# A change to a kernel

A Trainium2 kernel in raw Bass. Each change is traced through the code before it is run; then its result is given, and at the end why.

## The inputs

From the reference program:

~~~python
kernel_name = 'mk_flamingo_gated_d4_seqx_r8_b4f111'
~~~

The reference program's inputs, by name, type and shape:

~~~text
x: float32 [16, 128, 128]
ctx_1024: float32 [16, 128, 128]
mask_BxS2_bk0: bool [16, 128]
mask_Bx1xSxS2_ik1: int32 [16, 1, 128, 128]
mask_Bx1x1xS2_ik0: int32 [16, 1, 1, 128]
g_xattn: float32 [4]
g_ffn: float32 [4]
L0_xattn_ln_x_g: float32 [128]
L0_xattn_ln_x_b: float32 [128]
L0_xattn_ln_l_g: float32 [128]
L0_xattn_ln_l_b: float32 [128]
L0_xattn_q_gamma: float32 [64]
L0_xattn_k_gamma: float32 [64]
L0_xattn_W_q: float32 [128, 128]
L0_xattn_W_kv: float32 [128, 256]
L0_xattn_W_out: float32 [128, 128]
L0_xattn_b_out: float32 [128]
L0_ffn_gate_weight: float32 [16, 128]
L0_ffn_expert_up: float32 [16, 128, 64]
L0_ffn_expert_down: float32 [16, 64, 128]
L0_ffn_shared_up: float32 [128, 256]
L0_ffn_shared_down: float32 [256, 128]
L1_xattn_Wq: float32 [128, 1024]
L1_xattn_Wk: float32 [128, 1024]
L1_xattn_Wv: float32 [128, 1024]
L1_xattn_Wo: float32 [1024, 128]
L1_xattn_bo: float32 [128]
L1_ffn_W_fc: float32 [512, 128]
L1_ffn_b_fc: float32 [512]
L1_ffn_A_fc: float32 [16, 128]
L1_ffn_B_fc: float32 [512, 16]
L1_ffn_W_proj: float32 [128, 512]
L1_ffn_b_proj: float32 [128]
L1_ffn_A_proj: float32 [16, 512]
L1_ffn_B_proj: float32 [128, 16]
L2_xattn_Wq: float32 [128, 128]
L2_xattn_bq: float32 [128]
L2_xattn_Wk: float32 [128, 128]
L2_xattn_bk: float32 [128]
L2_xattn_Wv: float32 [128, 128]
L2_xattn_bv: float32 [128]
L2_xattn_Wo: float32 [128, 128]
L2_xattn_bo: float32 [128]
L2_ffn_gate_w: float32 [8, 128]
L2_ffn_expert_w: float32 [8, 128, 128]
L2_ffn_expert_b: float32 [8, 128]
L2_ffn_combine_w: float32 [128, 128]
L3_xattn_wq: float32 [128, 128]
L3_xattn_bq: float32 [128]
L3_xattn_wk: float32 [128, 128]
L3_xattn_bk: float32 [128]
L3_xattn_wv: float32 [128, 128]
L3_xattn_bv: float32 [128]
L3_xattn_wo: float32 [128, 128]
L3_xattn_bo: float32 [128]
L3_ffn_gate_weight: float32 [32, 128]
L3_ffn_e_score_correction_bias: float32 [32]
L3_ffn_experts_gate_up: float32 [32, 128, 128]
L3_ffn_experts_down: float32 [32, 128, 64]
L3_ffn_shared_gate_w: float32 [128, 128]
L3_ffn_shared_up_w: float32 [128, 128]
L3_ffn_shared_down_w: float32 [128, 128]
~~~

## The kernel

This version passes the check below. Parts that the changes do not touch are left out, as marked.

~~~python
import concourse.bass as bass
from concourse import mybir
from contextlib import ExitStack
F32 = mybir.dt.float32
BF16 = mybir.dt.bfloat16
I32 = mybir.dt.int32
U8 = mybir.dt.uint8
ALU = mybir.AluOpType
ACT = mybir.ActivationFunctionType
AX = mybir.AxisListType
P = 128
NB = 16
T = NB * P
GB = 4
NG = NB // GB
GT = GB * P
# ... lines 17 to 31 left out
class Kernel:
    def __init__(self, nc, ctx, dram, out):
        self.nc, self.ctx, self.dram, self.out = nc, ctx, dram, out
        self.psum = ctx.enter_context(nc.psum_tensor("psum", [P, 8, 512], F32))
        self.bank = [self.psum[:, i, :] for i in range(8)]
        sb = self.sb
        self.x = sb("x", [P, T])
        self.xnt = sb("xnt", [P, T])
        self.ctx_tok = sb("ctx_tok", [P, T])
        self.ctxt = sb("ctxt", [P, T])
        self.big = [sb(f"big{i}", [P, T]) for i in range(3)]
        self.negb = sb("negb", [P, T])
# ... lines 44 to 51 left out
        self.pick = sb("pick", [P, 8, P], BF16)
# ... lines 53 to 60 left out
        self.mv = sb("mv", [P, NB * 2])
# ... lines 62 to 71 left out
    def sb(self, name, shape, dt=F32):
        return self.ctx.enter_context(self.nc.sbuf_tensor(name, shape, dt))
    def sem(self, name):
        one = self.nc.alloc_semaphore(name)
# ... lines 76 to 78 left out
        self.own, made = [], []
# ... lines 80 to 106 left out
        for one in self.own:
# ... lines 108 to 110 left out
    def turned_masks(self):
        spare = self.mask2[:, :].bitcast(BF16)
# ... lines 113 to 115 left out
        for g, to in enumerate(self.turned_masks()[1:], 1):
# ... lines 117 to 119 left out
    def full_mask_rows(self, b, g):
        mask = self.turned_masks()[g]
        for r in range(4):
            of, to = slice(32 * r, 32 * r + 32), (r + g) % 4
# ... lines 124 to 148 left out
    def __init__(self, tensor, scalar, vector, gpsimd, sync, ready, added=None, over=None):
        self.tensor, self.scalar, self.vector, self.gpsimd, self.sync = tensor, scalar, vector, gpsimd, sync
        self.ready, self.added, self.over = ready, added, over
def in_turn(programs):
    for n, one in enumerate(programs):
# ... lines 154 to 161 left out
    def __init__(self, k, at=0):
        self.k, self.at = k, at
# ... lines 164 to 191 left out
def place_weights(k):
    for n, width in WEIGHTS.items():
        k.w[n] = {"g3": k.ctx_tok, "u3": k.big[1]}.get(n) or k.sb("w_" + n, [P, width])
# ... lines 195 to 198 left out
    k.loaded = {n: k.sem(n + "_loaded") for n in ("x", "second_x", "ctx", "second_ctx", "first", "mask", "xt", "ctxt", "rows")}
def first_loads(k, sp):
    d, half = k.dram, T // 2
# ... lines 202 to 206 left out
    sp.dma_start(k.mask0[:, :], d["mask0"]).then_inc(k.loaded["mask"], 16)
    sp.dma_start(k.ctx_tok[:, 0:half], d["ctx"][:, 0:half]).then_inc(k.loaded["ctx"], 16)
    sp.dma_start(k.ctx_tok[:, half:T], d["ctx"][:, half:T]).then_inc(k.loaded["second_ctx"], 16)
    sp.dma_start(k.xnt[:, :], d["xt"]).then_inc(k.loaded["xt"], 16)
    sp.dma_start(k.ctxt[:, :], d["ctxt"]).then_inc(k.loaded["ctxt"], 16)
    sp.dma_start(k.rows[:, :], d["rows"]).then_inc(k.loaded["rows"], 16)
    sp.dma_start(k.w["wo0"][:, :], d["wo0"]).then_inc(k.loaded["rows"], 16)
def constants(k, pool, made):
    pool.memset(k.ident[:, :], 0.0).then_inc(made, 1)
    pool.memset(k.headmask8[:, :], 1.0).then_inc(made, 1)
    pool.memset(k.ones8[:, :, :], 0.0).then_inc(made, 1)
    pool.memset(k.minus_half[:, :], -0.5)
    pool.wait_ge(made, 3)
    pool.affine_select(out=k.ident[:, :], in_=k.ident[:, :], compare_op=ALU.not_equal, fill=1.0,
                       base=0, pattern=[[-1, P]], channel_multiplier=1).then_inc(made, 1)
    m = k.headmask8[:, :]
    pool.affine_select(out=m, in_=m, compare_op=ALU.is_ge, fill=0.0, base=0, pattern=[[-8, 16]],
                       channel_multiplier=1).then_inc(made, 1)
    pool.wait_ge(made, 5)
    pool.affine_select(out=m, in_=m, compare_op=ALU.is_ge, fill=0.0, base=7, pattern=[[8, 16]],
                       channel_multiplier=-1).then_inc(made, 1)
# ... lines 228 to 230 left out
class NormalisedTail:
    def __init__(self, k, a, S, out, per):
        self.k, self.S, self.out, self.per = k, S, out, per
        self.xn = a.take(2 * P * per, "p (n c) -> p n c", n=2)
        self.mv = k.mv[:, :].rearrange("p (b two) -> p b two", two=2)
        self.var, self.r, self.t, self.nr, self.nm = (k.rstd[:, n * NB:(n + 1) * NB] for n in range(5))
        self.links = 0
    def link(self, pool, ins):
# ... lines 239 to 248 stand in the diff
        self.link(pool, pool.tensor_tensor(t, t, var, ALU.mult))
# ... lines 250 to 256 stand in the diff
        if n >= 2:
            act.wait_ge(S["turned"], n - 1)
        for i in range(self.per):
# ... lines 260 to 265 stand in the diff
        pe.wait_ge(S["normed"], n + 1)
        if n:
            pe.wait_ge(S["kept"], n)
        for i in range(self.per):
            mm = pe.transpose(self.out(n)[:, i * P:(i + 1) * P], self.xn[:, n % 2, i * P:(i + 1) * P],
                              self.k.ident[:, :])
        mm.then_inc(S["turned"], 1)
    def keep(self, act, n):
        S, w = self.S, self.per * P
        act.wait_ge(S["turned"], n + 1)
        act.activation(self.k.xnt[:, n * w:(n + 1) * w], self.out(n)[:, 0:w], ACT.Copy)\
           .then_inc(S["kept"], 1)
def latent_attention(k):
    nc, bank, psum = k.nc, k.bank, k.psum
# ... lines 280 to 283 left out
    own_w, other_w = a.take(384), a.take(256)
    own_b, other_b = a.take(384), a.take(256)
    bn = a.take(2 * NB * 6, "p (n c) -> p n c", c=6)
    var, std, root, t, far = (a.take(2 * NB) for _ in range(5))
    sq = a.take(2 * 384, "p (n c) -> p n c", n=2)
    sums, norm, nt = (a.take(6 * NB) for _ in range(3))
    qt = a.take(2 * P, "p (n c) -> p n c", n=2)
    kt = a.take(2 * 256, "p (n c) -> p n c", n=2)
    prob = a.take(2 * 512, "p (n c) -> p n c", n=2)
    probt = a.take(2 * 512, "p (n c) -> p n c", n=2)
    nmax, shift, rsum, rinv = (a.take(4, "p (n h) -> p n h", n=2) for _ in range(4))
    ot = a.take(2 * P, "p (n c) -> p n c", n=2)
    bn_new = a.take(6)
    wq, wkv, wo = (k.w[n] for n in ("wq0", "wkv0", "wo0"))
    mask = k.negb[0:1, :].bitcast(BF16)[:, 0:(NB + 1) * P].rearrange("p (b c) -> p b c", c=P)
# ... lines 299 to 311 stand in the diff
    def sync(sp):
        first_loads(k, sp)
        load_weights(k, sp, [0, 1, 2, 3])
        yield
        yield
    def tensor(pe):
        def weights():
            pe.wait_ge(S["gained"], 6)
            pe.wait_ge(S["made"], 1)
# ... lines 321 to 323 left out
                pe.matmul(bank[2][:, c * P:(c + 1) * P], shifts[:, 0, :], w, start=True, stop=True)
            pe.matmul(bank[3][:, 0:256], shifts[:, 1, :], wkv[:, :], start=True, stop=True).then_inc(S["centred"], 1)
        def project(n):
            of = slice(n * P, (n + 1) * P)
# ... lines 328 to 343 stand in the diff
                pe.wait_ge(S["tq"], n)
# ... lines 345 to 415 stand in the diff
            act.wait_ge(k.loaded["first"], 48)
            act.wait_ge(S["ident"], 6)
            for at, w, gain in ((0, wkv[:, P:2 * P], "ln_l_g"), (P, wq[:, :], "ln_l_g"), (2 * P, wkv[:, 0:P], "ln_l_g"),
                                (3 * P, wkv[:, :], "ln_x_g")):
                act.activation(gained[:, at:at + w.shape[1]], w, ACT.Copy, scale=k.col(gain)).then_inc(S["gained"], 1)
            for n, name in enumerate(("ln_l_b", "ln_x_b")):
                act.activation(shifts[:, n, :], k.ident[:, :], ACT.Identity, scale=0.0, bias=k.col(name))\
                   .then_inc(S["gained"], 1)
            act.wait_ge(S["centred"], 1)
            act.activation(own_w, bank[0][:, 0:384], ACT.Copy).then_inc(S["set"], 1)
            act.activation(other_w, bank[1][:, 0:256], ACT.Copy).then_inc(S["set"], 1)
            act.wait_ge(S["centred"], 2)
            act.activation(own_b, bank[2][:, 0:384], ACT.Copy).then_inc(S["set"], 1)
            act.activation(other_b, bank[3][:, 0:256], ACT.Copy).then_inc(S["set"], 1)
        def square(n):
            act.wait_ge(S["put"], n + 1)
            if n >= 2:
                act.wait_ge(S["sum"], n - 1)
            act.activation(sq[:, n % 2, :], slot(n)[:, 128:512], ACT.Square).then_inc(S["sq"], 1)
        def exponential(n):
            act.wait_ge(S["shift"], n + 1)
            if n >= 2:
# ... lines 438 to 444 stand in the diff
        def keep_weights(n):
            act.wait_ge(S["pturn"], n + 1)
            if n >= 2:
                act.wait_ge(S["pv"], n - 1)
            act.activation(probt[:, n % 2, :], bank[6][:, :], ACT.Copy).then_inc(S["pt"], 1)
        def keep_turned(n):
            act.wait_ge(S["turn"], n + 1)
            if n == 0:
                act.wait_ge(S["fixed"], 1)
            if n >= 2:
                act.wait_ge(S["score"], n - 1)
            act.activation(qt[:, n % 2, :], bank[3][:, 0:P], ACT.Copy, scale=k.col("q_gamma"))
            act.activation(kt[:, n % 2, :], bank[3][:, P:3 * P], ACT.Copy).then_inc(S["tq"], 1)
        def keep_gathered(n):
# ... lines 459 to 461 left out
            act.activation(ot[:, n % 2, :], bank[7][:, 0:P], ACT.Copy).then_inc(S["o"], 1)
        weights()
        act.wait_ge(k.loaded["mask"], 16)
        act.wait_ge(S["mask"], 2)
        act.activation(mask[:, 0:NB, :].rearrange("p b c -> p (b c)"), k.mask0[:, :], ACT.Identity, scale=-MASKED,
                       bias=k.floor[0:1, :]).then_inc(S["mask"], 1)
        act.wait_ge(S["stats"], 7)
        act.activation(std, var, ACT.Sqrt).then_inc(S["rooted"], 1)
        act.wait_ge(k.loaded["rows"], 32)
# ... lines 471 to 494 stand in the diff
        def link(ins):
            stats[0] += 1
            ins.then_inc(S["stats"], 1)
            dve.wait_ge(S["stats"], stats[0])
        def masks():
            dve.wait_ge(S["ident"], 6)
            dve.tensor_scalar(centre, k.ident[:, :], 1.0 / P, None, ALU.subtract).then_inc(S["made"], 1)
            dve.tensor_reduce(k.headmask4[:, :], k.headmask8[:, :].rearrange("p (g i) -> p i g", g=4), AX.X,
                              ALU.add).then_inc(S["made"], 1)
            dve.tensor_reduce(k.pick8[:, :], k.ident[:, :].rearrange("p (m j) -> p j m", j=8), AX.X, ALU.add)\
               .then_inc(S["made"], 1)
            dve.wait_ge(S["made"], 3)
            dve.tensor_copy(k.pick[:, :, :], k.pick8[:, :].unsqueeze(2).broadcast_to([P, 8, P])).then_inc(S["made"], 1)
        def roots():
            for n in range(2 * NB):
                if n % 8 == 0:
                    dve.wait_ge(k.loaded[("x", "second_x", "ctx", "second_ctx")[n // 8]], 16)
                src, b = (k.x, k.ctx_tok)[n // NB], n % NB
                ins = dve.bn_stats(bn[:, n, :], src[:, b * P:(b + 1) * P])
            link(ins)
# ... lines 515 to 523 left out
            link(dve.reciprocal(root, std))
            link(dve.tensor_tensor(t, root, root, ALU.mult))
            link(dve.tensor_tensor(t, t, var, ALU.mult))
            link(dve.tensor_scalar(t, t, -0.5, 1.5, ALU.mult, ALU.add))
            link(dve.tensor_tensor(root, root, t, ALU.mult))
        def gated():
# ... lines 530 to 533 left out
            dve.tensor_scalar(wo[:, :], wo[:, :], k.gate[:, 0:1], None, ALU.mult)
            for name in ("bq2", "bq3"):
                dve.tensor_scalar(k.col(name), k.col(name), 8.0 ** -0.5, None, ALU.mult)
            dve.scalar_tensor_tensor(out=k.col("q_gamma"), in0=k.col("q_gamma"), scalar=0.125, in1=k.col("k_gamma"),
                                     op0=ALU.mult, op1=ALU.mult).then_inc(S["fixed"], 1)
        def put(n):
            dve.wait_ge(S["proj"], n + 1)
            if n == 0:
# ... lines 542 to 550 stand in the diff
            dve.wait_ge(S["sq"], n + 1)
            dve.tensor_reduce(sums[:, 6 * n:6 * n + 6], sq[:, n % 2, :].rearrange("p (h c) -> p h c", c=64), AX.X,
# ... lines 553 to 559 stand in the diff
            dve.tensor_tensor(shift[:, n % 2, :], nmax[:, n % 2, :], norm[:, 6 * n:6 * n + 2], ALU.mult)\
               .then_inc(S["shift"], 1)
        def total(n):
            dve.wait_ge(S["exp"], n + 1)
            dve.reciprocal(rinv[:, n % 2, :], rsum[:, n % 2, :]).then_inc(S["inv"], 1)
        def residual_of(n):
            xb = k.x[:, n * P:(n + 1) * P]
            if n % GB == 0:
# ... lines 568 to 577 stand in the diff
            dve.wait_ge(S["stated"], 2 * n + 1)
            dve.bn_aggr(k.mv[:, 2 * n:2 * n + 2], bn_new).then_inc(S["stated"], 1)
        masks()
        roots()
        yield
        for s in range(STEPS):
# ... lines 584 to 587 left out
            if 0 <= s - 7 < NB:
                residual_of(s - 7)
            if 0 <= s - 6 < NB:
                total(s - 6)
            if s < NB:
# ... lines 593 to 598 stand in the diff
        def link(ins):
            done[0] += 1
            ins.then_inc(S["rms"], 1)
            pool.wait_ge(S["rms"], done[0])
        def norms(p):
            of = slice(12 * p, 12 * p + 12)
            pool.wait_ge(S["sum"], 2 * p + 2)
            link(pool.tensor_scalar(sums[:, of], sums[:, of], 1.0 / 64, 1e-16, ALU.mult, ALU.max))
            link(pool.tensor_tensor(norm[:, of], sums[:, of], k.minus_half[:, 0:12], ALU.pow))
            link(pool.tensor_tensor(nt[:, of], norm[:, of], norm[:, of], ALU.mult))
            link(pool.tensor_tensor(nt[:, of], nt[:, of], sums[:, of], ALU.mult))
            link(pool.tensor_scalar(nt[:, of], nt[:, of], -0.5, 1.5, ALU.mult, ALU.add))
            link(pool.tensor_tensor(norm[:, of], norm[:, of], nt[:, of], ALU.mult))
        def keys(n):
            kn = slot(n)[:, 256:512].rearrange("p (h c) -> p h c", c=64)
            pool.tensor_tensor(kn, kn, norm[:, 6 * n + 2:6 * n + 6].unsqueeze(2).broadcast_to([P, 4, 64]), ALU.mult)\
                .then_inc(S["key"], 1)
        def biased(g):
            xg = k.x[:, g * GT:(g + 1) * GT].rearrange("p (b c) -> p b c", b=GB)
            if g == 0:
                pool.wait_ge(S["fixed"], 1)
            pool.tensor_tensor(xg, xg, k.gated_bo[:, 4, :].unsqueeze(1).broadcast_to([P, GB, P]), ALU.add)\
                .then_inc(S["xb"], 1)
        constants(k, pool, S["ident"])
        pool.memset(mask[:, NB, :], 0.0).then_inc(S["mask"], 1)
        pool.memset(k.floor[:, :], MASKED).then_inc(S["mask"], 1)
        pool.memset(k.combt[:, :], 0.0)
        for piece in range(4):
            selector_piece(pool, k, 16, 64, S["sel"], piece)
        yield
        for s in range(STEPS):
            if s >= 2 and s % 2 == 0 and s < NB + 2:
                norms((s - 2) // 2)
                keys(s - 2)
# ... lines 633 to 643 stand in the diff
def small_head_attention(k, prev, tag, sub, names, bias_q, bias_k, bv, bo, mask_rows, set_mask, weights_of, selectors,
                         turn_mask=None):
    nc, bank, psum = k.nc, k.bank, k.psum
    a = Arena(k)
    qt = a.take(2 * GT, "p (n c) -> p n c", n=2)
    kt = a.take(2 * GT, "p (n c) -> p n c", n=2)
# ... lines 650 to 652 left out
    prob = a.take(2 * T, "p (n c) -> p n c", n=2)
    probt = a.take(4 * 512, "p (n c) -> p n c", n=4)
    nmax = a.take(2 * 16, "p (n h) -> p n h", n=2)
    rinv = a.take(P)
    ot = a.take(2 * P, "p (n c) -> p n c", n=2)
    bn = a.take(6)
    wq, wk, wv, wo = (k.w[n] for n in names)
    scale = 8.0 ** -0.5
    S = {n: k.sem(f"{tag}_" + n) for n in
         (*(("rotated",) if turn_mask else ()), "setup", "stepped", "zero", "proj", "k", "q", "v", "km", "vp", "score", "max", "sub", "exp", "turn", "pt", "pv",
          "inv", "on", "out", "added", "stated", "xb", "sel", "chain", "root", "normed", "turned", "kept")}
    after = NormalisedTail(k, a, S, lambda n: bank[4], 2)
# ... lines 665 to 667 left out
    def filled(b):
        return 3 + sum(fills(n) is not None for n in range(b))
# ... lines 670 to 672 left out
    def tensor(pe):
        def project(g, which, out):
            s = slice(g * GT, (g + 1) * GT)
            if which == 0:
                mm = pe.matmul(out[:, :], wk[:, :], k.ctxt[:, s], start=True, stop=True)
            elif which == 1:
                prev.ready(pe, g)
                mm = pe.matmul(out[:, :], wq[:, :], k.xnt[:, s], start=True, stop=True)
            else:
                for b in range(GB):
                    mm = pe.matmul(out[:, b * P:(b + 1) * P],
                                   k.ctxt[:, (g * GB + b) * P:(g * GB + b + 1) * P], wv[:, :],
                                   start=True, stop=True)
            mm.then_inc(S["proj"], 1)
        def score(b):
            c, q = b % 2, qt[:, (b // GB) % 2, (b % GB) * P:(b % GB + 1) * P]
            for half in range(2):
                if b:
                    pe.wait_ge(S["sub"], 2 * b - 1 + half)
                elif half:
                    prev.added(pe)
                    pe.wait_ge(S["v"], 1)
                for g in (2 * half, 2 * half + 1):
                    for rows, lhs, rhs in mask_rows(b, g):
                        pe.matmul(bank[g][rows, :].rearrange("p (i c) -> p i c", i=4), lhs,
                                  rhs.unsqueeze(1).broadcast_to([rhs.shape[0], 4, P]),
                                  start=True, stop=False, skip_group_check=True)
            pe.wait_ge(S["q"], b // GB + 1)
            pe.wait_ge(S["km"], b + 1)
            for g in range(4):
                r = slice(32 * g, 32 * g + 32)
                mm = pe.matmul(bank[g][:, :], q[r, :], km[r, c, :, :].rearrange("p i c -> p (i c)"),
                               start=False, stop=True, skip_group_check=True)
            mm.then_inc(S["score"], 1)
        def turn(b, g):
            n = 4 * b + g
            if g % 2 == 0:
                pe.wait_ge(S["exp"], 2 * b + g // 2 + 1)
            if g == 0 and b >= 6 and b % 2 == 0:
                pe.wait_ge(S["kept"], (b - 6) // 2 + 1)
            if n >= 2:
                pe.wait_ge(S["pt"], n - 1)
            for i in range(4):
                h = 4 * g + i
                mm = pe.transpose(bank[4 + g % 2][:, i * P:(i + 1) * P],
                                  prob[:, b % 2, h * P:(h + 1) * P], k.ident[:, :])
            mm.then_inc(S["turn"], 1)
        def gather(b):
# ... lines 721 to 723 left out
            for g in range(4):
                pe.wait_ge(S["pt"], 4 * b + g + 1)
# ... lines 726 to 736 left out
        def out(b, fills_before):
            pe.wait_ge(S["on"], b + 1)
            if b:
                pe.wait_ge(S["added"], b)
            pe.wait_ge(S["v"] if fills_before % 3 == 0 else S["k"] if fills_before % 3 == 1 else S["q"],
                       -(-fills_before // 3))
            pe.matmul(bank[7][:, 0:P], ot[:, b % 2, :], wo[:, :], start=True, stop=True)\
              .then_inc(S["out"], 1)
# ... lines 745 to 852 left out
    def vector(dve):
        gate = k.gate[:, sub:sub + 1]
        def residual_of(b):
            xb = k.x[:, b * P:(b + 1) * P]
# ... lines 857 to 869 left out
            dve.tensor_tensor(ot[:, b % 2, :], bank[6][:, 0:P], rinv, ALU.mult).then_inc(S["on"], 1)
# ... lines 871 to 904 left out
def wide_attention(k, prev, tag, out_t, loads):
    nc, bank, psum, sub = k.nc, k.bank, k.psum, 2
    a = Arena(k)
    qt = a.take(2 * 1024, "p (n c) -> p n c", n=2)
    kt = a.take(2 * 1024, "p (n c) -> p n c", n=2)
    v = a.take(2 * 1024, "p (n c) -> p n c", n=2)
    prob = a.take(2 * 2048, "p (n h c) -> p n h c", n=2, h=16)
    probt = a.take(4 * 512, "p (n c) -> p n c", n=4)
    nmax = a.take(32, "p (n h) -> p n h", n=2)
    rsum = a.take(32, "p (n h) -> p n h", n=2)
    rinv = a.take(32, "p (n h) -> p n h", n=2)
    bn = a.take(6)
    ot = k.big[2][:, :].rearrange("p (n c) -> p n c", n=2)
    wq, wk, wv, wo = (k.w[n] for n in ("wq1", "wk1", "wv1", "wo1"))
    S = {n: k.sem(f"{tag}_" + n) for n in
         ("xb", "fill", "fillv", "kq", "v", "score", "max", "sub", "exp", "sum", "inv", "norm", "turn",
          "pt", "pv", "ot", "out", "read", "stated", "chain", "root", "normed", "turned", "kept")}
    after = NormalisedTail(k, a, S, lambda n: bank[7], 1)
# ... lines 923 to 939 left out
    def tensor(pe):
# ... lines 941 to 951 left out
        def score(u, half):
            if u:
                pe.wait_ge(S["sub"], 2 * u - 1 + half)
            elif half:
                prev.added(pe)
            pe.wait_ge(S["kq"], 4 * u + 4)
            for c in range(4):
                for r in range(2):
                    rows, at = slice(64 * r, 64 * r + 64), half * 512 + c * P
                    mm = pe.matmul(bank[2 * half + r][:, c * P:(c + 1) * P], qt[rows, u % 2, at:at + P],
                                   kt[rows, u % 2, at:at + P], start=True, stop=True)
            mm.then_inc(S["score"], 1)
        def turn(u, half):
            pe.wait_ge(S["norm"], 2 * u + half + 1)
            for t in (2 * half, 2 * half + 1):
                if t == 0:
                    pe.wait_ge(S["v"], 2 * u + 2)
                elif t == 1 and u:
                    pe.wait_ge(S["ot"], 2 * u)
                elif t > 1:
                    pe.wait_ge(S["pt"], 4 * u + t - 1)
                for n in range(4):
                    c, r = 2 * t + n // 2, n % 2
                    mm = pe.transpose(bank[4 + t % 2][:, n * P:(n + 1) * P],
                                      prob[:, u % 2, 8 * half + 4 * r + c % 4, :], k.ident[:, :])
                mm.then_inc(S["turn"], 1)
# ... lines 978 to 994 left out
        def project(u):
            pe.wait_ge(S["ot"], 2 * u + 2)
            if u + 1 == U:
                pe.wait_ge(S["read"], u)
            for c in range(8):
                one, other = wo[:, c * P:(c + 1) * P], ot[:, u % 2, c * P:(c + 1) * P]
                if u >= NB:
                    one, other = other, one
                mm = pe.matmul(bank[6][:, 0:P], one, other, start=(c == 0), stop=(c == 7))
            mm.then_inc(S["out"], 1)
# ... lines 1005 to 1084 left out
    def scalar(act):
# ... lines 1086 to 1096 left out
        def keep_turned(u, t):
            act.wait_ge(S["turn"], 4 * u + t + 1)
            act.activation(probt[:, t, :], bank[4 + t % 2][:, :], ACT.Copy).then_inc(S["pt"], 1)
# ... lines 1100 to 1145 left out
    def vector(dve):
# ... lines 1147 to 1160 left out
            dve.tensor_reduce(rsum[:, u % 2, h], prob[:, u % 2, h, :], AX.X, ALU.add).then_inc(S["sum"], 1)
            dve.wait_ge(S["sum"], 2 * u + half + 1)
            dve.reciprocal(rinv[:, u % 2, h], rsum[:, u % 2, h]).then_inc(S["inv"], 1)
        def finish(u):
# ... lines 1165 to 1171 left out
            xb = k.x[:, tokens(u)]
# ... lines 1173 to 1202 left out
class Route:
    NONE, MARK = -3e38, 3e38
# ... lines 1205 to 1207 left out
        self.spread, self.at = spread, at
# ... lines 1209 to 1224 left out
        self.S = {n: k.sem(f"{tag}_" + n) for n in
                  ("logit", "st", "turn", "chain", "shift", "exp", "parts", "turn2", "comb", "stored")}
    def logits(self, pe, prev, groups):
        k, S = self.k, self.S
# ... lines 1229 to 1233 left out
    def turn(self, pe):
        k, S = self.k, self.S
        pe.wait_ge(S["st"], 1)
        for c in range(GB):
            mm = pe.transpose(k.bank[5][:, c * P:(c + 1) * P], self.st[:, c * P:(c + 1) * P], k.ident[:, :])
        mm.then_inc(S["turn"], 1)
    def turn_back(self, pe, n):
        k, S, rows = self.k, self.S, 3 * self.E
# ... lines 1242 to 1253 left out
    def scores(self, act):
        k, S = self.k, self.S
        act.wait_ge(S["logit"], NG)
        act.activation(self.st, k.bank[self.at][:, :], ACT.Sigmoid if self.kind == "sigmoid" else ACT.Copy)\
           .then_inc(S["st"], 1)
# ... lines 1259 to 1261 left out
    def keep(self, act, n):
        k, S, rows = self.k, self.S, 3 * self.E
        g, whole = self.turns[n]
        act.wait_ge(S["turn2"], n + 1)
        if whole:
            act.activation(k.chosen[0:self.E, g * GT:(g + 1) * GT], k.bank[7][0:self.E, :], ACT.Copy)\
               .then_inc(S["comb"], 1)
            return
        act.activation(k.combt[0:rows, g * GT:(g + 1) * GT], k.bank[7][0:rows, :], ACT.Copy)\
           .then_inc(S["comb"], 1)
    def choose(self, dve):
        k, S, E, G, best = self.k, self.S, self.E, self.G, self.best
# ... lines 1274 to 1282 left out
        def mark(marked, val, n, count):
            for b in range(NB):
                ins = dve.max(best[:, b, :], val[:, b, 0:n])
# ... lines 1286 to 1288 left out
            for b in range(NB):
                ins = dve.match_replace(marked[:, b, :], best[:, b, :], val[:, b, :], self.MARK)
            link(ins)
        def ranked(val, out, count, cmp, rank):
            for e in range(G):
                ins = dve.memset(rank[:, :, e:e + 1], float(G - 1 - e))
# ... lines 1295 to 1306 left out
        for c in range(GB):
            ins = dve.tensor_copy(s[:, c::GB, :], k.bank[5][:, c * P:(c + 1) * P]
# ... lines 1309 to 1321 left out
        else:
# ... lines 1323 to 1342 left out
            for b in range(0, NB, 4):
                ins = dve.tensor_tensor(v[:, b:b + 4, 0:E].rearrange("p t (g s) -> p t g s", s=gs),
# ... lines 1345 to 1359 left out
def feed_forward(k, prev, tag, sub, tiles, function, ahead, lags, one_down=False, routing=None, spare=(), bias=None,
                 requantise=None, joint=False, on_act=False, head=None):
    nc, bank = k.nc, k.bank
# ... lines 1363 to 1379 left out
    if not last_sub:
        tail = Arena(k, TAIL_AT)
        xn = tail.take(2 * GT, "p (n c) -> p n c", n=2)
        bn, mv = tail.take(6 * GB, "p (b c) -> p b c", b=GB), tail.take(2 * NB, "p (b c) -> p b c", b=NB)
# ... lines 1384 to 1395 left out
    S = {n: k.sem(f"{tag}_" + n) for n in names}
    weighted = [t[3] is not None for t in tiles]
    W = sum(weighted)
    def made(n):
# ... lines 1400 to 1402 left out
    B = len(up_banks)
    head = head or B
    y = (bank[6], bank[6] if second else bank[2])
    turned = bank[7]
# ... lines 1407 to 1423 left out
    def tensor(pe):
# ... lines 1425 to 1447 left out
        def down(n):
# ... lines 1449 to 1468 left out
            for b in range(GB):
                mm = pe.matmul(y[g % 2][:, b * P:(b + 1) * P], h[:, b * P:(b + 1) * P], tiles[j][4],
                               start=j == 0 and b == 0, stop=j == J - 1,
                               skip_group_check=True)
            mm.then_inc(S["down"], 1)
        def turn(g):
            pe.wait_ge(S["normed"], g + 1)
            if g:
                pe.wait_ge(S["kept"], g)
            for b in range(GB):
                mm = pe.transpose(turned[:, b * P:(b + 1) * P], xn[:, g % 2, b * P:(b + 1) * P],
                                  k.ident[:, :])
            mm.then_inc(S["turned"], 1)
# ... lines 1482 to 1513 left out
    def scalar(act):
# ... lines 1515 to 1525 left out
        def scale_group(g):
# ... lines 1527 to 1529 left out
            for b in range(GB):
                at = g * GB + b
                ins = act.activation(xn[:, g % 2, b * P:(b + 1) * P], k.x[:, at * P:(at + 1) * P], ACT.Identity,
                                     scale=rstd[:, at:at + 1], bias=shift[:, at:at + 1])
# ... lines 1534 to 1557 left out
    def vector(dve):
# ... lines 1559 to 1575 left out
            dve.tensor_tensor(h3[:, c % H, :], weights, ring[n % R], ALU.mult).then_inc(S["made"], 1)
# ... lines 1577 to 1583 left out
        def statistics(g):
            dve.wait_ge(S["added"], g + 1)
            for b in range(GB):
                ins = dve.bn_stats(bn[:, b, :], k.x[:, (g * GB + b) * P:(g * GB + b + 1) * P])
            ins.then_inc(S["stated"], 1)
            dve.wait_ge(S["stated"], g + 1)
            for b in range(GB):
                ins = dve.bn_aggr(mv[:, g * GB + b, :], bn[:, b, :])
            ins.then_inc(S["aggr"], 1)
        def normalise_group(g):
# ... lines 1594 to 1596 left out
            for b in range(GB):
                dst = xn[:, g % 2, b * P:(b + 1) * P]
                ins = dve.tensor_scalar(dst, k.x[:, (g * GB + b) * P:(g * GB + b + 1) * P],
# ... lines 1600 to 1617 left out
    def gpsimd(pool):
# ... lines 1619 to 1625 left out
        def reciprocal_root(n):
            g0, g1 = roots[n]
            done = [(6 if on_act else 5) * n]
            of = slice(g0 * GB, g1 * GB)
# ... lines 1630 to 1666 left out
    def sync(sp):
# ... lines 1668 to 1670 left out
        def keep_chosen(g):
            of = slice(g * GT, (g + 1) * GT)
# ... lines 1673 to 1703 left out
class Requantise:
    def __init__(self, k, a, bank):
        self.k, self.bank = k, bank
# ... lines 1707 to 1709 left out
        self.chain, self.peaked, self.reduced, self.lora = (
            k.sem("l1w_" + n) for n in ("chain", "peak", "reduced", "lora"))
        self.weights = (k.w["wfc"], k.w["wproj"])
        self.done = 0
    def link(self, dve, ins):
        self.done += 1
        ins.then_inc(self.chain, 1)
        dve.wait_ge(self.chain, self.done)
    def vector(self, dve, m):
        k, bank, q, step_size, per_step = self.k, self.bank, self.q, self.step_size, self.per_step
# ... lines 1720 to 1735 left out
        elif 11 <= m <= 22:
# ... lines 1737 to 1742 left out
            elif piece == 2:
                self.link(dve, dve.tensor_scalar(q, q, -128.0, 127.0, ALU.max, ALU.min))
            elif piece == 3:
                self.link(dve, dve.scalar_tensor_tensor(out=q, in0=q, scalar=step_size[:, n:n + 1],
                                                        in1=w[:, :], op0=ALU.mult, op1=ALU.subtract))
            elif piece == 4:
# ... lines 1749 to 1753 left out
    def tensor(self, pe, m):
        k, bank = self.k, self.bank
# ... lines 1756 to 1758 left out
        elif m == 9:
# ... lines 1760 to 1762 left out
        elif m == 13:
            pe.wait_ge(self.chain, 2)
            pe.matmul(bank[:, :], k.w["afc"][:, :], k.w["bfct"][:, :], start=True, stop=True).then_inc(self.lora, 1)
        elif m == 19:
            pe.wait_ge(self.chain, 10)
# ... lines 1768 to 1771 left out
def build(nc, dram, out):
    ctx = ExitStack()
    with ctx:
# ... lines 1775 to 1781 left out
        up1 = [(cut("wfc", j), k.cols[:, C_BFC + j:C_BFC + j + 1], None, None, cut("wproj", j)) for j in range(4)]
        up2 = [(cut("ew2", j), k.cols[:, C_EB + j:C_EB + j + 1], None, k.sels[:, j * P:(j + 1) * P],
                w["comb2"][:, :]) for j in range(8)]
        up3 = [(cut("g3", j), None, cut("u3", j), k.sels[:, j * P:(j + 1) * P], cut("down3", j)) for j in range(16)]
        up3 += [(w["sg3"][:, :], None, w["su3"][:, :], None, w["sd3"][:, :])]
# ... lines 1787 to 1793 stand in the diff
            return wide_attention(k, prev, "ab1", k.big[0], g3u3)
        def f1(prev):
            return feed_forward(k, prev, "f1", 3, up1, ACT.Gelu, ahead=2, lags=(1, 3, 4), on_act=True,
                                bias=k.gated_bo[:, 3, :])
        def a2(prev):
# ... lines 1799 to 1801 left out
        def f2(prev):
            return feed_forward(k, prev, "f2", 5, up2, ACT.Silu, ahead=12, lags=(4, 7, 8), on_act=True, one_down=True,
                                spare=(k.big[0], k.big[2], k.negb),
# ... lines 1805 to 1810 left out
        def f3(prev):
            return feed_forward(k, prev, "f3", 7, up3, ACT.Silu, ahead=16, lags=(0, 0, 0),
                                spare=(k.big[0], k.big[2], k.negb, k.ctxt),
# ... lines 1814 to 1870 left out
    row = np.concatenate([gates, a["L2_xattn_bv"], a["L3_xattn_bv"], a["L3_ffn_e_score_correction_bias"],
                          a["L2_xattn_bo"], a["L3_xattn_bo"], a["L1_xattn_bo"], a["L1_ffn_b_proj"],
                          a["L0_xattn_b_out"]])
# ... lines 1874 to 1889 left out
~~~

## The check

Each version is built for the chip and then run in the instruction-level simulator with its race detector on. The run must end, and the outputs must be finite and agree with the reference within bounds. A version can fail by a data race, a semaphore race, a deadlock, NaN or inf, wrong values, a read of memory that it has not written, or a refusal by the build. The simulator fills memory that was never written with NaN and refuses most reads of bytes that still belong to an earlier tile. The race detector takes semaphore waits and drains, with what follows from them, as order. Queue order serves between TensorE's matmuls and transposes, except in the row-tile case below; on another engine it does not order a compute instruction's write after an earlier compute instruction's read, whatever the distance. It also counts as data races, when nothing orders them, two engines on one PSUM bank and 32-partition quadrant, reads included; two matmuls from different row tiles of one tiling mode into one bank and quadrant; and two Pool instructions in which different Q7 cores both read or both write the same 16 partitions, the cores being counted from each operand's start partition. A wait on an engine's compute instruction covers its earlier compute instructions. Most reads of SBUF or PSUM bytes last written under another tensor's name are refused, padding included.

## Change 1, to the kernel above

~~~diff
--- before.py
+++ after.py
@@ -239,10 +239,11 @@
         self.links += 1
         ins.then_inc(self.S["chain"], 1)
         pool.wait_ge(self.S["chain"], self.links)
-    def root(self, pool, n):
-        S, of = self.S, slice(n * self.per, (n + 1) * self.per)
+    def root(self, pool, n, to=None):
+        to = to or n + 1
+        S, of = self.S, slice(n * self.per, to * self.per)
         var, r, t, nr, nm = (one[:, of] for one in (self.var, self.r, self.t, self.nr, self.nm))
-        pool.wait_ge(S["stated"], 2 * (n + 1) * self.per)
+        pool.wait_ge(S["stated"], 2 * to * self.per)
         self.link(pool, pool.tensor_scalar(var, self.mv[:, of, 1], LN_EPS, None, ALU.add))
         self.link(pool, pool.tensor_tensor(r, var, self.k.minus_half[:, of], ALU.pow))
         self.link(pool, pool.tensor_tensor(t, r, r, ALU.mult))
@@ -250,7 +251,7 @@
         self.link(pool, pool.tensor_scalar(t, t, 0.5, -1.5, ALU.mult, ALU.add))
         self.link(pool, pool.tensor_tensor(nr, r, t, ALU.mult))
         pool.tensor_scalar(r, nr, -1.0, None, ALU.mult)
-        pool.tensor_tensor(nm, self.mv[:, of, 0], nr, ALU.mult).then_inc(S["root"], 1)
+        pool.tensor_tensor(nm, self.mv[:, of, 0], nr, ALU.mult).then_inc(S["root"], to - n)
     def scale(self, act, n):
         S = self.S
         act.wait_ge(S["root"], n + 1)
@@ -260,6 +261,16 @@
             b = n * self.per + i
             ins = act.activation(self.xn[:, n % 2, i * P:(i + 1) * P], self.k.x[:, b * P:(b + 1) * P], ACT.Identity,
                                  scale=self.r[:, b:b + 1], bias=self.nm[:, b:b + 1])
+        ins.then_inc(S["normed"], 1)
+    def scale_last(self, dve, n):
+        S = self.S
+        dve.wait_ge(S["root"], n + 1)
+        dve.wait_ge(S["turned"], n - 1)
+        dve.wait_ge(S["normed"], n)
+        for i in range(self.per):
+            b = n * self.per + i
+            ins = dve.tensor_scalar(self.xn[:, n % 2, i * P:(i + 1) * P], self.k.x[:, b * P:(b + 1) * P],
+                                    self.r[:, b:b + 1], self.nm[:, b:b + 1], ALU.mult, ALU.add)
         ins.then_inc(S["normed"], 1)
     def turn(self, pe, n):
         S = self.S
@@ -299,13 +310,16 @@
     S = {n: k.sem("a0_" + n) for n in
          ("ident", "made", "mask", "gained", "centred", "set", "stats", "rooted", "gates", "fixed", "proj", "put", "sq",
           "sum", "rms", "key", "turn", "tq", "score", "max", "shift", "exp", "inv", "pturn", "pt", "pv", "o", "out",
-          "half", "added", "stated", "xb", "sel", "chain", "root", "normed", "turned", "kept")}
+          "half", "half_score", "half_out", "added", "stated", "xb", "sel", "chain", "root", "normed", "turned", "kept")}
     after = NormalisedTail(k, a, S, lambda n: bank[6] if n < 6 else bank[4], 2)
-    STEPS, LAST = NB + 7, NB + 5
-    def root_step(p):
-        return 2 * p + (9 if p < 6 else 8)
-    def turn_step(p):
-        return root_step(p) + (2 if p < 5 else 1)
+    STEPS = NB + 7
+    ROOTS = {11: (0, 2), 15: (2, 4), 17: (4, 5), 19: (5, 6), 20: (6, 7)}
+    SCALES = {12: 0, 13: 1, 16: 2, 17: 3, 18: 4, 20: 5, 21: 6}
+    TURNS = {13: 0, 14: 1, 17: 2, 18: 3, 19: 4, 20: 5, 21: 6}
+    def scores(n, h):
+        return bank[4 + n % 2][:, 256 * h:256 * h + 256]
+    def projected(n, h):
+        return bank[7][:, P:2 * P] if n == NB - 1 and h else bank[2][:, h * P:(h + 1) * P]
     def slot(n):
         n %= 9
         return k.big[n // 3][:, n % 3 * 640:n % 3 * 640 + 640]
@@ -328,16 +342,12 @@
             if n == 0:
                 pe.wait_ge(k.loaded["xt"], 16)
                 pe.wait_ge(S["set"], 4)
-            elif n >= 2:
-                pe.wait_ge(S["put"], n - 1)
-            pe.matmul(bank[n % 2][:, 0:384], k.xnt[:, of], own_w, start=True, stop=True)
+            else:
+                pe.wait_ge(S["put"], n)
+            pe.matmul(bank[0][:, 0:384], k.xnt[:, of], own_w, start=True, stop=True)
             if n == 0:
                 pe.wait_ge(k.loaded["ctxt"], 16)
-            else:
-                pe.wait_ge(S["put"], n)
-            if n >= 7:
-                pe.wait_ge(S["half"], n - 6)
-            pe.matmul(bank[2][:, 0:256], k.ctxt[:, of], other_w, start=True, stop=True).then_inc(S["proj"], 1)
+            pe.matmul(bank[1][:, 0:256], k.ctxt[:, of], other_w, start=True, stop=True).then_inc(S["proj"], 1)
         def turn(n):
             pe.wait_ge(S["key"], n + 1)
             if n:
@@ -345,71 +355,80 @@
             for to, at in enumerate((128, 384, 256)):
                 mm = pe.transpose(bank[3][:, to * P:(to + 1) * P], slot(n)[:, at:at + P], k.ident[:, :])
             mm.then_inc(S["turn"], 1)
-        def score(n):
-            if n == 0:
-                pe.wait_ge(S["mask"], 3)
-                pe.wait_ge(S["made"], 4)
+        def score(n, h):
+            if h == 0:
+                if n == 0:
+                    pe.wait_ge(S["mask"], 3)
+                    pe.wait_ge(S["made"], 4)
+                elif n >= 2:
+                    pe.wait_ge(S["exp"], n - 1)
+                for i in range(2):
+                    pe.matmul(scores(n, i).rearrange("p (i c) -> p i c", i=2), k.pick[0:1, 0, :],
+                              mask[:, n::NB - n, :][:, 0:2, :], start=i == 0, stop=False, skip_group_check=True)
+                pe.wait_ge(S["tq"], n + 1)
             else:
-                pe.wait_ge(S["exp"], n)
-            for h in range(2):
-                pe.matmul(bank[4 + h][:, 0:256].rearrange("p (i c) -> p i c", i=2), k.pick[0:1, 0, :],
-                          mask[:, n::NB - n, :][:, 0:2, :], start=True, stop=False)
-            pe.wait_ge(S["tq"], n + 1)
-            for h in range(2):
-                r = slice(64 * h, 64 * h + 64)
-                mm = pe.matmul(bank[4 + h][:, 0:256], qt[r, n % 2, :], kt[r, n % 2, :], start=False, stop=True)
-            mm.then_inc(S["score"], 1)
+                pe.wait_ge(S["half_score"], n + 1)
+            r = slice(64 * h, 64 * h + 64)
+            mm = pe.matmul(scores(n, h), qt[r, n % 2, :], kt[r, n % 2, :], start=False, stop=h == 1,
+                           skip_group_check=True)
+            mm.then_inc(S[("half_score", "score")[h]], 1)
         def turn_weights(n):
             pe.wait_ge(S["exp"], n + 1)
             if n:
                 pe.wait_ge(S["pt"], n)
-            if n >= 6 and n % 2 == 0:
-                pe.wait_ge(S["kept"], (n - 6) // 2 + 1)
-            elif n == NB - 1:
-                pe.wait_ge(S["kept"], 6)
+            before = sum(step < n + 6 for step in TURNS)
+            if before:
+                pe.wait_ge(S["kept"], before)
             for c in range(4):
                 mm = pe.transpose(bank[6][:, c * P:(c + 1) * P], prob[:, n % 2, c * P:(c + 1) * P], k.ident[:, :])
             mm.then_inc(S["pturn"], 1)
         def gather(n):
             pe.wait_ge(S["pt"], n + 1)
             if n:
-                pe.wait_ge(S["added"], n)
+                pe.wait_ge(S["o"], n)
             for half, at in enumerate((512, 0)):
                 for h in range(2):
                     mm = pe.matmul(bank[7][64 * h:64 * h + 64, 0:P], slot(n)[:, at + 64 * h:at + 64 * h + 64],
                                    probt[:, n % 2, (2 * h + half) * P:(2 * h + half + 1) * P],
                                    start=half == 0, stop=half == 1, skip_group_check=True)
             mm.then_inc(S["pv"], 1)
-        def out(n):
-            pe.wait_ge(S["o"], n + 1)
-            pe.wait_ge(S["put"], min(NB, n + 7))
-            if n == 0:
-                pe.wait_ge(S["fixed"], 1)
-            for h in range(2):
-                r, y = slice(64 * h, 64 * h + 64), (bank[2][:, 256:384], bank[7][:, P:2 * P])[h]
-                mm = pe.matmul(y, ot[r, n % 2, :], wo[r, :], start=True, stop=True)
-            mm.then_inc(S["out"], 1)
+        def out(n, h):
+            if h == 0:
+                pe.wait_ge(S["o"], n + 1)
+                if n == 0:
+                    pe.wait_ge(S["fixed"], 1)
+                    pe.wait_ge(S["set"], 4)
+                else:
+                    pe.wait_ge(S["added"], n)
+            else:
+                pe.wait_ge(S["half_out"], n + 1)
+            r = slice(64 * h, 64 * h + 64)
+            mm = pe.matmul(projected(n, h), ot[r, n % 2, :], wo[r, :], start=True, stop=True)
+            mm.then_inc(S[("half_out", "out")[h]], 1)
         weights()
         yield
         for s in range(STEPS):
-            if s == LAST:
-                yield
             if 0 <= s - 4 < NB:
                 turn(s - 4)
+            if 0 <= s - 7 < NB:
+                out(s - 7, 0)
             if 0 <= s - 6 < NB:
                 turn_weights(s - 6)
             if 0 <= s - 7 < NB:
-                out(s - 7)
-            if s < NB:
+                out(s - 7, 1)
+            if 6 <= s < NB:
                 project(s)
             if 0 <= s - 4 < NB:
-                score(s - 4)
-            if 0 <= s - 6 < NB:
+                score(s - 4, 0)
+            if s < 6:
+                project(s)
+            elif s - 6 < NB:
                 gather(s - 6)
-            for p in range(NB // 2 - 1):
-                if s == turn_step(p):
-                    pe.wait_ge(S["pt"], min(NB, s - 5))
-                    after.turn(pe, p)
+            if 0 <= s - 4 < NB:
+                score(s - 4, 1)
+            if s in TURNS:
+                after.turn(pe, TURNS[s])
+        yield
         after.turn(pe, NB // 2 - 1)
     def scalar(act):
         def weights():
@@ -438,7 +457,7 @@
                 act.wait_ge(S["pturn"], n - 1)
                 act.wait_ge(S["inv"], n - 1)
             for h in range(2):
-                ins = act.activation(prob[:, n % 2, 256 * h:256 * h + 256], bank[4 + h][:, 0:256], ACT.Exp,
+                ins = act.activation(prob[:, n % 2, 256 * h:256 * h + 256], scores(n, h), ACT.Exp,
                                      scale=norm[:, 6 * n + h:6 * n + h + 1], bias=shift[:, n % 2, h:h + 1],
                                      accum_out=rsum[:, n % 2, h:h + 1])
             ins.then_inc(S["exp"], 1)
@@ -471,24 +490,21 @@
         act.activation(k.gate[:, :], k.rows[:, R_G:R_G + 8], ACT.Tanh).then_inc(S["gates"], 1)
         yield
         for s in range(STEPS):
-            for p in range(NB // 2 - 1):
-                if s == turn_step(p) + 1:
-                    after.keep(act, p)
-            if s == LAST:
-                yield
+            if s - 1 in TURNS:
+                after.keep(act, TURNS[s - 1])
+            if 0 <= s - 4 < NB:
+                keep_turned(s - 4)
+            if 0 <= s - 6 < NB:
+                keep_weights(s - 6)
             if 0 <= s - 1 < NB:
                 square(s - 1)
-            if 0 <= s - 4 < NB:
-                keep_turned(s - 4)
             if 0 <= s - 5 < NB:
                 exponential(s - 5)
             if 0 <= s - 6 < NB:
-                keep_weights(s - 6)
                 keep_gathered(s - 6)
-            for p in range(NB // 2 - 1):
-                if s == root_step(p) + 1:
-                    after.scale(act, p)
-        after.scale(act, NB // 2 - 1)
+            if s in SCALES:
+                after.scale(act, SCALES[s])
+        yield
         after.keep(act, NB // 2 - 1)
     def vector(dve):
         stats = [0]
@@ -542,9 +558,9 @@
                 dve.wait_ge(S["set"], 4)
             if n >= 9:
                 dve.wait_ge(S["pv"], n - 8)
-            dve.scalar_tensor_tensor(out=slot(n)[:, 0:384], in0=bank[n % 2][:, 0:384], scalar=root[:, n:n + 1],
+            dve.scalar_tensor_tensor(out=slot(n)[:, 0:384], in0=bank[0][:, 0:384], scalar=root[:, n:n + 1],
                                      in1=own_b, op0=ALU.mult, op1=ALU.add)
-            dve.scalar_tensor_tensor(out=slot(n)[:, 384:640], in0=bank[2][:, 0:256],
+            dve.scalar_tensor_tensor(out=slot(n)[:, 384:640], in0=bank[1][:, 0:256],
                                      scalar=root[:, NB + n:NB + n + 1], in1=other_b, op0=ALU.mult, op1=ALU.add)\
                .then_inc(S["put"], 1)
         def squares(n):
@@ -553,7 +569,7 @@
                               ALU.add).then_inc(S["sum"], 1)
         def maximum(n):
             dve.wait_ge(S["score"], n + 1)
-            dve.tensor_reduce(nmax[:, n % 2, :], psum[:, 4:6, 0:256], AX.X, ALU.max, negate=True).then_inc(S["max"], 1)
+            dve.tensor_reduce(nmax[:, n % 2, :], psum[:, 4 + n % 2, :].rearrange("p (h c) -> p h c", h=2), AX.X, ALU.max, negate=True).then_inc(S["max"], 1)
             if n >= 2:
                 dve.wait_ge(S["exp"], n - 1)
             dve.wait_ge(S["max"], n + 1)
@@ -568,10 +584,10 @@
                 dve.wait_ge(S["xb"], n // GB + 1)
             dve.wait_ge(S["out"], n + 1)
             dve.wait_ge(S["inv"], n + 1)
-            dve.scalar_tensor_tensor(out=xb, in0=bank[2][:, 256:384], scalar=rinv[:, n % 2, 0:1], in1=xb, op0=ALU.mult,
+            dve.scalar_tensor_tensor(out=xb, in0=projected(n, 0), scalar=rinv[:, n % 2, 0:1], in1=xb, op0=ALU.mult,
                                      op1=ALU.add).then_inc(S["half"], 1)
             dve.wait_ge(S["half"], n + 1)
-            dve.scalar_tensor_tensor(out=xb, in0=bank[7][:, P:2 * P], scalar=rinv[:, n % 2, 1:2], in1=xb, op0=ALU.mult,
+            dve.scalar_tensor_tensor(out=xb, in0=projected(n, 1), scalar=rinv[:, n % 2, 1:2], in1=xb, op0=ALU.mult,
                                      op1=ALU.add).then_inc(S["added"], 1)
             dve.wait_ge(S["added"], n + 1)
             dve.bn_stats(bn_new, xb).then_inc(S["stated"], 1)
@@ -593,6 +609,7 @@
                 put(s)
             if s == 0:
                 gated()
+        after.scale_last(dve, NB // 2 - 1)
         yield
     def gpsimd(pool):
         done = [0]
@@ -633,11 +650,10 @@
                 keys(s - 1)
             if s % 2 == 1 and s < 2 * NG:
                 biased(s // 2)
-            for p in range(NB // 2 - 1):
-                if s == root_step(p):
-                    after.root(pool, p)
-        yield
-        after.root(pool, NB // 2 - 1)
+            if s in ROOTS:
+                after.root(pool, *ROOTS[s])
+        after.root(pool, NB // 2 - 1, NB // 2)
+        yield
     def ready(eng, g):
         eng.wait_ge(S["kept"], 2 * g + 2)
     return Stage(tensor, scalar, vector, gpsimd, sync, ready)
@@ -1787,7 +1803,7 @@
         g3u3 = [(w["g3"], dram["g3"]), (w["u3"], dram["u3"])]
         def f0(prev):
             return feed_forward(k, prev, "f0", 1, up0, ACT.Silu, ahead=24, lags=(1, 3, 4), requantise=Requantise,
-                                head=6, spare=(k.ctx_tok, *k.big, k.negb),
+                                head=5, spare=(k.ctx_tok, *k.big, k.negb),
                                 routing=dict(E=16, groups=4, top_groups=2, top=4, kind="sigmoid", gate_w=w["gate0"],
                                              factor=2.5, at=3))
         def ab1(prev):
~~~

### Trace

1. Hunks in diff order.
 - `root` gains `to`: `chain`, `stated`, a `root` increment of `to - n`.
 - New `scale_last` on Vector: writes `xn`; waits on `root`, `turned`, `normed`.
 - Semaphores `half_score`, `half_out`; tables `ROOTS`, `SCALES`, `TURNS`; helpers `scores` (bank 4 or 5) and `projected` (bank 2, last half in bank 7).
 - `project` moves to banks 0 and 1.
 - `score` puts both heads in one bank; `turn_weights`, `gather`, `out` change waits; the PE loop is reordered.
 - ScalarE loop reordered; Vector operands follow the new banks; Pool takes `ROOTS`; yields move; f0 takes `head=5`.

2. `root`. `root(0, 2)` takes columns 0:4 and waits `stated` 8, blocks 0 to 3; it adds 2, so `scale(0)` (1) and `scale(1)` (2) are served. `(2,4)` waits 16, `(4,5)` 20, `(5,6)` 24, `(6,7)` 28, `(7,8)` 32. The increments total 8. The other attentions' default `to` still adds 1. `r` has no increment of its own, but `nm` follows it on Pool and a wait covers earlier instructions.

3. `scale_last(7)`: could it overwrite `xn[:, 1]` while a transpose reads it, or race on `normed`? It waits `turned` 6, so `turn(5)` has finished, and `normed` 7, so ScalarE's seven increments precede its own. `root` 8 covers `r`, `nm` and, through `stated` 32, the residual writes of x. Both scalars are fp32 [P,1]; ALU.mult then ALU.add equals scale and bias. `turn(7)` waits `normed` 8. Closed.

4. `project` on banks 0 and 1. Trip 0 waits `set` 4, so ScalarE has read the folded weights. Trip n waits `put` n; the increment sits on the second Vector read (bank 1) and covers the first (bank 0). Trip 15 waits 15. The removed `half` wait guarded bank 2, where `project` no longer writes. Closed.

5. `score`: do the heads, in row tiles 0:64 and 64:128, now race in one bank? For h=1 the code runs `pe.wait_ge(S["half_score"], n + 1)`, and h=0's matmul increments that on completion. The mask matmuls have one contraction row and precede it in the queue, so they are covered too.
 Bits: mask i=0 has start=True and clears the 2 KiB bank on all quadrants; i=1 finds columns 256:512 clear and overwrites; both heads then accumulate. The Trainium skill's PSUM page names this idiom: `first_mm` only on the first matmul, disjoint columns. Columns 0:256 never see stop=True, but that page says `last_mm` has no observable effect, and the group check is skipped.

6. Reuse of banks 4 and 5: `score(n)` waits `exp` n-1, so exp(n-2), the last reader of that bank, is done; max(n-2) came before it through `shift`. Trip 2 waits 1, trip 15 waits 14. max(n) and exp(n) share a bank, but `shift` orders them. The new `maximum` operand is 512 columns as [P,2,256], giving two maxima. `nmax[n%2]` is rewritten only after shift(n-2), through that same chain. Closed.

7. `out`: both heads of n < 15 share bank 2. h=1 waits `half_out` n+1, so the row tiles are ordered; its start=True clears bits, not data. h=0 waits `added` n, so Vector has read both halves of the previous block. Trip 0 waits `set` 4, covering `own_b` in bank 2. Trip 15 writes h=1 in bank 7 columns 128:256; `o` 16 means ScalarE has finished with gather 15's output. Closed.

8. `gather` now waits `o` n rather than `added` n. Bank 7 then holds only the gathered block, which ScalarE has read by `o` n. Does `rinv` lose an order? `residual_of` itself waits `added` n+1 before its statistics, so Vector's later `reciprocal` follows the reads. Closed.

9. The PE loop drops `pe.wait_ge(S["pt"], min(NB, s - 5))` before `after.turn`, which writes bank 6 for n < 6. At step 13 `gather(7)` earlier in the step waits `pt` 8, keep_weights(7); at step 20 `gather(14)` waits 15. The reads are over. In reverse, `turn_weights(n)` waits `before`: at n=8 (step 14) 1, at n=15 (step 21) 6. Closed. `turn(6)` writes bank 4 after `normed` 7, set behind exp(14) on ScalarE.

10. Could the reorder deadlock? Step 4: turn(0) needs key 1 from Pool step 2; score(0,0) needs keep_turned(0), early in ScalarE step 4; project(4) needs put 4 from Vector step 3.
 Step 14: turn_weights(8) needs keep(0), first in ScalarE step 14, which needs PE step 13.
 Step 20: `turn(5)` needs scale(5), last in ScalarE step 20; that needs pturn 15 and pv 15, both issued earlier in PE step 20, and root 6 from Pool step 19 (residual 11, Vector step 18).
 Step 21: scale(6) needs root 7, hence residual 13 and out(13) of PE step 20; turn_weights(15) needs keep(5), first in ScalarE step 21. No cycle in the printed lines. Vector's calls at lines 584 to 587 are left out; the printed dependencies do not need them later than the old order allowed.

11. Yields: two in every program, as before. All 23 steps now precede the second yield, and only `after.turn(7)` and `after.keep(7)` follow. `turn(7)` waits `kept` 7 and `normed` 8; the latter implies `root` 8 and `stated` 32, so every Vector read of banks 2 and 7 is finished for what PE issues later.

12. f0's early matmuls with `head=5`, if issued before `turn(7)`, would be safe in banks 0, 1, 3, 5 and 6, whose last readers PE has waited past (`put` through `key`, `tq`, `exp`, `kept` 6). Banks 2, 4 and 7 would still be open. The bank list, `in_turn` and the use of `head` are left out, so nothing can be concluded; the narrowing from 6 to 5 fits a bank being held back.

13. Forecast: no printed line yields a fault. The riskiest new access is the second head's matmul into the bank of the first from another row tile, closed by `pe.wait_ge(S["half_score"], n + 1)`, and likewise by `half_out` in bank 2. The remaining doubt is f0's unseen head banks, where a bank race would be the failure. A pass is expected.

Verdict before the run: it passes the check (chance of passing: 77 in 100).

### Result

The version passed the check. It also gave the right result on a Trainium2 chip.

## Why change 1 passed

A near version failed with a data race:

~~~text
PsumBankConflict: PSUM bank conflict (core 0): PE WRITE(psum) and the earlier PE WRITE(psum) both use PSUM bank 4, partitions 0-31, and nothing orders them: the earlier instruction is PE instruction #20 and engine PE is only synchronized with PE instructions through #17. PSUM collision: two Tensor Engine matmuls from different row tiles (stationary operands at SBUF partitions 0 and 64, tiling mode 64x128) write the same PSUM bank quadrant (partitions 0-127 and 0-127) without ordering. The PE array runs different row tiles of one tiling mode concurrently; on trn2 this is NRT error 1004 (PSUM_COLLISION) at 4 or more fp32 columns per matmul and silently wrong sums at 1-2 columns.
[cut]
~~~

From that version to this one:

~~~diff
--- before.py
+++ after.py
@@ -311,5 +311,5 @@
          ("ident", "made", "mask", "gained", "centred", "set", "stats", "rooted", "gates", "fixed", "proj", "put", "sq",
           "sum", "rms", "key", "turn", "tq", "score", "max", "shift", "exp", "inv", "pturn", "pt", "pv", "o", "out",
-          "half", "added", "stated", "xb", "sel", "chain", "root", "normed", "turned", "kept")}
+          "half", "half_score", "half_out", "added", "stated", "xb", "sel", "chain", "root", "normed", "turned", "kept")}
     after = NormalisedTail(k, a, S, lambda n: bank[6] if n < 6 else bank[4], 2)
     STEPS = NB + 7
@@ -367,9 +367,10 @@
                               mask[:, n::NB - n, :][:, 0:2, :], start=i == 0, stop=False, skip_group_check=True)
                 pe.wait_ge(S["tq"], n + 1)
+            else:
+                pe.wait_ge(S["half_score"], n + 1)
             r = slice(64 * h, 64 * h + 64)
             mm = pe.matmul(scores(n, h), qt[r, n % 2, :], kt[r, n % 2, :], start=False, stop=h == 1,
                            skip_group_check=True)
-            if h == 1:
-                mm.then_inc(S["score"], 1)
+            mm.then_inc(S[("half_score", "score")[h]], 1)
         def turn_weights(n):
             pe.wait_ge(S["exp"], n + 1)
@@ -400,8 +401,9 @@
                 else:
                     pe.wait_ge(S["added"], n)
+            else:
+                pe.wait_ge(S["half_out"], n + 1)
             r = slice(64 * h, 64 * h + 64)
             mm = pe.matmul(projected(n, h), ot[r, n % 2, :], wo[r, :], start=True, stop=True)
-            if h == 1:
-                mm.then_inc(S["out"], 1)
+            mm.then_inc(S[("half_out", "out")[h]], 1)
         weights()
         yield
~~~

The place most likely to break is `scores(n, h)`. Both heads now write one bank, 4 for even n, from row tiles at partitions 0 and 64 (`r = slice(64 * h, 64 * h + 64)`). Each covers all 128 output partitions. The old code gave each head its own bank, `bank[4 + h]`.

The task's checker rules and the Trainium skill's PSUM page both say that TensorE queue order does not separate different row tiles of one tiling mode in one bank and quadrant. The line that holds is `pe.wait_ge(S["half_score"], n + 1)`: head 0 increments on completion and head 1 waits for it.

The near version lacks that wait and increments only at h == 1. Its message names PSUM bank 4, partitions 0 and 64 and tiling mode 64x128. That likely means the two head matmuls of the first score, although the message gives instruction numbers and no source line. For the race detector, the work placed between the heads did not order them.

`out` puts both heads in bank 2 for n < 15. `half_out` orders them in the same way. The near version lacked this too, but its message does not report that pair.

The accumulation is sound as well: one `start=i == 0` clears the bank's bits, and the heads use disjoint columns.

The trace in hindsight. The forecast was right. Step 5 decided it, and step 7 covered the same hazard in `out`.

Step 12 has one false detail. It gives "kept 6" as the wait past bank 6's last reader. In ScalarE step 21 `keep(5)` comes first and `keep_weights(15)` reads bank 6 after it. The wait that covers that read is `pt` 16 in `gather(15)`, so the claim about bank 6 still holds.

The recounted values elsewhere agree: `root` totals 2+2+1+1+1+1 = 8, `before` is 1 at n = 8 and 6 at n = 15, and `(5, 6)` waits `stated` 24.

Step 12 rested on left-out lines for f0's head banks, and its reading of `head=5` was a guess. Step 10 relied on unseen calls in the Vector loop. The pass settles both doubts for this version.

To carry over. When two matmuls of one tiling mode whose stationary operands start at different partitions are moved into one PSUM bank and quadrant, check for a completion wait or an explicit drain between them, because the race detector does not take other TensorE work in between as order between row tiles.
